# A change to a kernel

A Trainium2 kernel in Tile. Each change is traced through the code before it is run; then its result is given, and at the end why.

## The inputs

From the reference program:

~~~python
kernel_name = 'mk_conv_seq_d1_conv_nchw384_a830e4'
def setup_inputs(seed: int = 0):
    np.random.seed(seed)
    _w = jnp.asarray
    def _rec_inputs():
        import jax
        import jax.numpy as jnp
        _gk = jax.random.key(seed)
        x = -0.0005058 + 1 * jax.random.normal(jax.random.fold_in(_gk, 1), (4, 384, 48, 48), jnp.float32)
        return x
    x = _rec_inputs()
    def _L0_conv_setup():
        import jax, jax.numpy as jnp
        import numpy as np
        from jax import lax
        DIM = 384
        NUM_HEADS = 8
        HEAD_DIM = DIM // NUM_HEADS
        KS = 7
        LN_EPS = 1e-06
        BN_EPS = 1e-05
        def _layernorm(t, g, b):
            mu = jnp.mean(t, axis=-1, keepdims=True)
            var = jnp.mean(jnp.square(t - mu), axis=-1, keepdims=True)
            return (t - mu) * lax.rsqrt(var + LN_EPS) * g + b
        key = jax.random.key(seed)
        ks = jax.random.split(key, 8)
        B, C, H, W = (4, DIM, 48, 48)
        x = jax.random.normal(ks[0], (B, C, H, W), dtype=jnp.float32)
        conv_w = jax.random.normal(ks[1], (C, 1, KS, KS), dtype=jnp.float32) * (1.0 / KS)
        bn_gamma = jnp.ones((C,), jnp.float32)
        bn_beta = jnp.zeros((C,), jnp.float32)
        bn_mean = jnp.zeros((C,), jnp.float32)
        bn_var = jnp.ones((C,), jnp.float32)
        ln_gamma = jnp.ones((C,), jnp.float32)
        ln_beta = jnp.zeros((C,), jnp.float32)
        qkv_w = jax.random.normal(ks[2], (3 * C, C), dtype=jnp.float32) * C ** (-0.5)
        qkv_b = jnp.zeros((3 * C,), jnp.float32)
        proj_w = jax.random.normal(ks[3], (C, C), dtype=jnp.float32) * C ** (-0.5)
        proj_b = jnp.zeros((C,), jnp.float32)
        return dict(x=x, conv_w=conv_w, bn_gamma=bn_gamma, bn_beta=bn_beta, bn_mean=bn_mean, bn_var=bn_var, ln_gamma=ln_gamma, ln_beta=ln_beta, qkv_w=qkv_w, qkv_b=qkv_b, proj_w=proj_w, proj_b=proj_b)
    _L0_conv_all = _L0_conv_setup()
    _L0_conv_in = {k: v for k, v in _L0_conv_all.items() if k in ('conv_w', 'bn_gamma', 'bn_beta', 'bn_mean', 'bn_var', 'ln_gamma', 'ln_beta', 'qkv_w', 'qkv_b', 'proj_w', 'proj_b', )}
    del _L0_conv_all
    return {
        "x": x,
        "L0_conv_conv_w": _L0_conv_in["conv_w"],
        "L0_conv_bn_gamma": _L0_conv_in["bn_gamma"],
        "L0_conv_bn_beta": _L0_conv_in["bn_beta"],
        "L0_conv_bn_mean": _L0_conv_in["bn_mean"],
        "L0_conv_bn_var": _L0_conv_in["bn_var"],
        "L0_conv_ln_gamma": _L0_conv_in["ln_gamma"],
        "L0_conv_ln_beta": _L0_conv_in["ln_beta"],
        "L0_conv_qkv_w": _L0_conv_in["qkv_w"],
        "L0_conv_qkv_b": _L0_conv_in["qkv_b"],
        "L0_conv_proj_w": _L0_conv_in["proj_w"],
        "L0_conv_proj_b": _L0_conv_in["proj_b"],
    }
~~~

## The kernel

This version passes the check below. Parts that the changes do not touch are left out, as marked.

~~~python
from collections import deque
from contextlib import ExitStack
from itertools import chain, cycle
import concourse.bass as bass
import concourse.tile as tile
from concourse import mybir
from concourse.masks import make_identity
from concourse._compat import with_exitstack
F32 = mybir.dt.float32
AF = mybir.ActivationFunctionType
ALU = mybir.AluOpType
AX = mybir.AxisListType
P = 128
NH = 8
HD = 48
KS = 7
LN_EPS = 1e-6
BN_EPS = 1e-5
SAFE = 1e15
RG = 8
BATCH = 6
NSLOT = 12
X_SLOTS = 4, 7
# ... lines 24 to 29 stand in the diff
    tails = a[288:384].rearrange("(h c r) f -> h r c f", h=2, c=3)
    return [(0, heads[0]), (48, tails[0]), (64, heads[1]), (112, tails[1])]
@with_exitstack
def unshifted_pass(
    ctx: ExitStack,
    tc: tile.TileContext,
    x: bass.AP,
    conv_w: bass.AP,
    bn: bass.AP,
# ... lines 39 to 46 left out
    inside: bass.AP,
    judge,
):
    nc = tc.nc
    B, C, N = x.shape
    W = 48
    H = N // W
    CC = C // P
    G = RG * W
    NG = N // G
    NB = G // P
    NP = NH // 2
    KB = N // P
    SCALE = float(HD) ** -0.5
    HA = HD + 1
    NT = B * NG
    PAD = KS // 2
    const = ctx.enter_context(tc.tile_pool(name="const", bufs=1))
    big = ctx.enter_context(tc.tile_pool(name="big", bufs=1))
    work = ctx.enter_context(tc.tile_pool(name="work", bufs=2))
    dram = ctx.enter_context(tc.tile_pool(name="dram", bufs=2, space=bass.MemoryType.DRAM))
    ps_r = ctx.enter_context(tc.tile_pool(name="ps_r", bufs=2, space=bass.MemoryType.PSUM))
    ps_o = ctx.enter_context(tc.tile_pool(name="ps_o", bufs=2, space=bass.MemoryType.PSUM))
# ... lines 70 to 76 left out
    def two_banks():
        return next(either)()
    def over_chunks(a):
        return a.rearrange("p (o g) -> p o g", o=1).to_broadcast([P, CC, G])
    def load_packed(dst, src, queue=nc.sync, tails=None):
        for p0, piece in segments(src):
            by = tails if tails and p0 % 64 else queue
            by.dma_start(out=dst[p0 : p0 + piece.shape[0]], in_=piece)
    xn = {}
    def load_x(b, g):
        t = big.tile([P, CC, G], F32, tag=f"xn{g}", name=f"xn{b}_{g}")
        load_packed(t, x[b, :, g * G : (g + 1) * G])
        xn[b, g] = t
    slabs = {}
    def load_slab(b, g, tails=None):
        first, end = max(0, g * RG - PAD), min(H, (g + 1) * RG + PAD)
        t = work.tile([P, CC, (RG + 2 * PAD) * W], F32, tag="slab", name=f"slab{b}_{g}")
        load_packed(t[:, :, 0 : (end - first) * W], x[b, :, first * W : end * W], tails=tails)
        slabs[b, g] = (t, first, end)
# ... lines 96 to 101 left out
    natural = const.tile([P, CC, T0 + 3], F32, tag="natural", name="natural")
    norms = const.tile([P, 6, CC], F32, tag="norms", name="norms")
    vec = const.tile([P, CC, T0 + 3], F32, tag="vec", name="vec")
    cw, shift, gain, beta = vec[:, :, 0:T0], vec[:, :, T0], vec[:, :, T0 + 1], vec[:, :, T0 + 2]
    inv = const.tile([P, CC], F32, tag="inv", name="inv")
    neg_half = const.tile([P, CC], F32, tag="neg_half", name="neg_half")
    qk_vec = const.tile([P, 2, CC], F32, tag="qk_vec", name="qk_vec")
    vbp = const.tile([P, CC, 1], F32, tag="vbp", name="vbp")
    pb = const.tile([P, CC], F32, tag="pb", name="pb")
    ident = const.tile([P, P], F32, tag="ident", name="ident")
    mean_w = const.tile([P, P], F32, tag="mean_w", name="mean_w")
    eps = const.tile([P, 1], F32, tag="eps", name="eps")
    nc.gpsimd.memset(neg_half, -0.5)
# ... lines 115 to 120 stand in the diff
    nc.scalar.dma_start(out=taps_in, in_=conv_w)
    load_slab(0, 0)
    load_x(0, 0)
    nc.gpsimd.tensor_scalar_add(inv, norms[:, 3], BN_EPS)
    nc.gpsimd.tensor_tensor(inv, inv, neg_half, ALU.pow)
    nc.vector.tensor_copy(natural[:, :, T0 + 1 :], norms[:, 4:6].rearrange("p v c -> p c v"))
    nc.vector.tensor_mul(inv, inv, norms[:, 0])
    nc.vector.tensor_mul(natural[:, :, T0], norms[:, 2], inv)
    nc.vector.tensor_sub(natural[:, :, T0], norms[:, 1], natural[:, :, T0])
    for c in range(CC):
        nc.vector.tensor_scalar(
            natural[:, c, 0:T0], taps_in[:, c], inv[:, c : c + 1], None, ALU.mult
        )
    queues = cycle((nc.gpsimd, nc.scalar, nc.gpsimd))
    for c in range(CC):
        for r, n, first in ((0, HD, 0), (64, HD, 1), (48, 16, 6), (112, 16, 7)):
            head = first + 2 * c if first < 6 else first
            ch = head * HD + (16 * c if first >= 6 else 0)
            while n:
                part = min(n, P - ch % P)
                next(queues).dma_start(
                    out=vec[r : r + part, c, :],
                    in_=natural[ch % P : ch % P + part, ch // P, :],
                )
                r, n, ch = r + part, n - part, ch + part
    w_qk = const.tile([P, CC, 2, CC, P], F32, tag="w_qk", name="w_qk")
    w_v = const.tile([P, CC, C], F32, tag="w_v", name="w_v")
    w_o = const.tile([P, CC, C], F32, tag="w_o", name="w_o")
    diagonals = [
        work.tile([P, 2, C], F32, tag="pt", name="pt", bufs=5) for _ in range(-(-PE_TAPS // 6))
    ]
    staged = [
        big.tile([P, CC, C], F32, tag=f"k{NG - 1 - i}", name=f"staged{i}") for i in range(2)
    ]
    load_packed(w_v, qkv_wT[:, 2 * C :])
    load_packed(staged[1], qkv_wT[:, C : 2 * C])
    load_packed(staged[0], qkv_wT[:, 0:C])
    load_x(0, 1)
    for g in range(2, NG):
        load_x(0, g)
    with nc.allow_non_contiguous_dma(reason="a few vectors, once"):
        for j in range(2):
            r = 64 * j
            nc.gpsimd.dma_start(out=qk_vec[r : r + HD], in_=qk_b[j, :, :, 0:CC])
            for c in range(CC):
                nc.gpsimd.dma_start(
                    out=qk_vec[r + HD : r + 64, :, c], in_=qk_b[j, 16 * c : 16 * c + 16, :, CC]
                )
        load_packed(vbp, v_b.rearrange("o c -> c o"), nc.gpsimd)
    nc.gpsimd.dma_start(out=pb, in_=proj_b)
    load_packed(w_o, proj_wT)
    loads.close()
    taps = sorted(range(KS * KS), key=lambda t: (abs(t // KS - PAD), abs(t % KS - PAD)))
    accs = {}
    def window(slab, a, g, first, end, c, tap):
        dy, dx = tap // KS - PAD, tap % KS - PAD
        r0, r1 = max(g * RG, -dy), min((g + 1) * RG, H - dy)
        c0, c1 = max(0, -dx), min(W, W - dx)
        if r0 >= r1:
            return None
        img = slab[:, c, : (end - first) * W].rearrange("p (h w) -> p h w", w=W)
        a = a.rearrange("p (h w) -> p h w", w=W)
        return (
            img[:, r0 + dy - first : r1 + dy - first, c0 + dx : c1 + dx],
            a[:, r0 - g * RG : r1 - g * RG, c0:c1],
        )
    def conv_ops(t):
        b, g = divmod(t, NG)
        if t + 1 < NT:
            load_slab(*divmod(t + 1, NG))
        slab, first, end = slabs[b, g]
        acc = work.tile([P, CC, G], F32, tag="acc", name=f"acc{t}", bufs=3)
# ... lines 193 to 212 stand in the diff
        for i, tap in enumerate(taps[:PE_TAPS]):
            nc.scalar.mul(diagonal(i), ident, cw[:, 0, tap : tap + 1])
    first_sum = accumulator()[:, 0, :G]
    coming_products = deque(enumerate(taps[:PE_TAPS]))
    def first_products(n):
        slab, first, end = slabs[0, 0]
        for _ in range(n):
            i, tap = coming_products.popleft()
            src, part = window(slab, first_sum, 0, first, end, 0, tap)
            nc.tensor.matmul(
                part, lhsT=diagonal(i), rhs=src, start=i == 0, stop=i == PE_TAPS - 1
            )
    def norm_slots(t):
        return (6, 9) if t else (8, 10)
    def spare(t, s, half):
# ... lines 228 to 234 stand in the diff
        if g:
            time -= {(2, 0): 0.7, (4, 1): 1.4}.get((s, half), 0.0)
        if t == 0:
            time -= {(7, 1): 1.1, (8, 1): 1.4, (9, 1): 1.1, (11, 0): 5.0}.get((s, half), 0.0)
        elif t + 1 < NT:
            time -= {(5, 1): 2.3, (6, 1): 2.2, (7, 1): 2.3, (9, 0): 0.4, (10, 0): 4.5}.get(
# ... lines 241 to 258 stand in the diff
    due = [
        (points.index(("slot", t - 1, norm_slots(t - 1)[0], 0)), t * each) for t in range(1, NT)
    ]
    share = {}
    def plan(done):
        done = float(done)
        given = round(done)
        for i, point in enumerate(points):
            ahead = [(sum(room[i:end]), n - done) for end, n in due if end > i]
            rate = max((n / time for time, n in ahead[: 2 * NG]), default=0.0)
            done += rate * room[i]
            share[point] = round(done) - given
            given = round(done)
    def convolve(*point):
        for _ in range(share[point]):
            next(stream)
    few = G // 32
    def spread(s):
        return s.rearrange("p (k i) -> p k i", i=1).to_broadcast([P, few, 32])
    class Norm:
        def __init__(self, src):
            self.src = src
            self.buf = work.tile([P, CC, G], F32, tag="sq", name="sq")
        def squares(self):
            nc.scalar.activation(self.buf, self.src, AF.Square)
        def square_jobs(self):
            for c in range(CC):
                yield lambda c=c: nc.scalar.activation(
                    self.buf[:, c, :], self.src[:, c, :], AF.Square
                )
        def add(self, src):
            nc.vector.tensor_add(self.buf[:, 0, :], src[:, 0, :], src[:, 1, :])
            nc.vector.tensor_add(self.buf[:, 0, :], self.buf[:, 0, :], src[:, 2, :])
        def sum(self):
            self.add(self.src)
        def sum_squares(self):
            self.add(self.buf)
        def mean(self):
            self.m = two_banks()[:, 0, :G]
            nc.tensor.matmul(self.m, lhsT=mean_w, rhs=self.buf[:, 0, :], start=True, stop=True)
        def mean_kept(self):
# ... lines 300 to 302 left out
            nc.scalar.copy(self.m, m)
        def mean_of(self, src):
            self.m = two_banks()[:, 0, :G]
            project(self.m, lambda c: mean_w, lambda c: src[:, c, :])
        def centre(self):
            nc.vector.tensor_sub(self.src, self.src, over_chunks(self.m))
        def root(self):
            y, u = self.buf[:, 1, :], self.buf[:, 2, :]
            nc.scalar.activation(u, self.m, AF.Ln, bias=eps)
            nc.scalar.activation(y, u, AF.Exp, scale=-0.5)
            nc.scalar.activation(u, y, AF.Square)
        def newton(self):
            y, u = self.buf[:, 1, :], self.buf[:, 2, :]
            nc.vector.scalar_tensor_tensor(u, self.m, eps, u, ALU.add, ALU.mult)
            nc.vector.scalar_tensor_tensor(u, u, -1.0, y, ALU.add, ALU.mult)
            nc.vector.scalar_tensor_tensor(y, u, -0.5, y, ALU.mult, ALU.add)
            return over_chunks(y)
        def out(self):
            part = work.tile([P, few], F32, tag="part", name="part")
            parts = dram.tile([32, 4, few], F32, tag="parts", name="parts")
            self.four = work.tile([P, 4 * few], F32, tag="four", name="four")
            nc.vector.transpose(self.buf[:, 1, :], self.buf[:, 0, :])
            nc.vector.tensor_reduce(
                part, self.buf[:, 1, :].rearrange("p (k i) -> p k i", i=32), AX.X, ALU.add
            )
            nc.sync.dma_start(out=parts.rearrange("i q k -> q i k"), in_=part)
            nc.sync.dma_start(
# ... lines 330 to 332 left out
                .to_broadcast([4, 32, 4 * few]),
            )
        def few_in(self):
            self.v = work.tile([P, few], F32, tag="few", name="few")
            nc.vector.tensor_reduce(
                self.v, self.four.rearrange("p (q k) -> p k q", k=few), AX.X, ALU.add
            )
        def few_centre(self):
# ... lines 341 to 343 left out
            nc.vector.scalar_tensor_tensor(
                self.src, over_chunks(m), -1.0 / C, self.src, ALU.mult, ALU.add
            )
        def few_variance(self):
            self.few_in()
            nc.vector.tensor_scalar(self.v, self.v, 1.0 / C, LN_EPS, ALU.mult, ALU.add)
        def few_root(self):
            self.y = work.tile([P, few], F32, tag="few_y", name="few_y")
            self.u = work.tile([P, few], F32, tag="few_u", name="few_u")
            nc.scalar.activation(self.u, self.v, AF.Ln)
            nc.scalar.activation(self.y, self.u, AF.Exp, scale=-0.5)
            nc.scalar.activation(self.u, self.y, AF.Square)
        def few_newton(self):
            u, y = self.u, self.y
            nc.vector.tensor_mul(u, u, self.v)
            nc.vector.scalar_tensor_tensor(u, u, -1.0, y, ALU.add, ALU.mult)
            nc.vector.scalar_tensor_tensor(y, u, -0.5, y, ALU.mult, ALU.add)
            nc.vector.transpose(self.buf[:, 2, :], spread(y))
            return over_chunks(self.buf[:, 2, :])
        def scale(self, rs):
            nc.vector.tensor_mul(self.src, self.src, rs)
    def project(dst, weights, src, n=G):
        for c in range(CC):
            nc.tensor.matmul(dst, lhsT=weights(c), rhs=src(c), start=c == 0, stop=c == CC - 1)
    def gather_tails(dst, src):
        for c in range(CC):
            for r in (0, 64):
                nc.sync.dma_start(
                    out=dst[r + 16 * c : r + 16 * c + 16], in_=src[r + HD : r + 64, c, :]
                )
    keys, values = {}, {}
    def from_x(b, g, before=None, ao=None):
        src = xn[b, g]
# ... lines 377 to 384 left out
        def value(blk, r):
            project(
                r[:, :C],
                lambda c: src[:, c, blk * P : (blk + 1) * P],
                lambda c: w_v[:, c, :],
            )
            yield
            nc.scalar.copy(v[:, blk, :, 0:HD], r[:, :C].rearrange("p (h d) -> p h d", d=HD))
            yield
        def key(u, r):
            project(r[:, :G], lambda c: w_qk[:, c, 1, u, :], lambda c: src[:, c, :])
            yield
            nc.scalar.activation(
                k[:, u, :], r[:, :G], AF.Identity, bias=qkb[:, 1, u : u + 1]
# ... lines 399 to 401 left out
            yield
        def query(u, r):
            project(r[:, :G], lambda c: w_qk[:, c, 0, u, :], lambda c: src[:, c, :])
            queries_of_group.append(r)
            yield
            if u == CC - 1:
                for i, q in enumerate(queries_of_group):
                    nc.scalar.activation(
                        src[:, i, :], q[:, :G], AF.Identity, bias=qkb[:, 0, i : i + 1]
                    )
            yield
        def output(co, r):
            project(r[:, :G], lambda c: w_o[:, c, co * P : (co + 1) * P], lambda c: ao[:, c, :])
            yield
            finish(before, co, r[:, :G])
            yield
        todo = [(value, i) for i in range(NB)] + [(key, i) for i in range(CC)]
        todo += [(query, i) for i in range(CC)]
        if ao is not None:
            todo += [(output, i) for i in range(CC)]
        while todo:
            r = two_banks()
            steps = [f(i, r[:, j, :]) for j, (f, i) in enumerate(todo[:2])]
            todo = todo[2:]
            for step in steps + steps:
# ... lines 427 to 456 stand in the diff
    def scale_rows(i, c):
        heads = staged[i][:, c, 0:288].rearrange("p (u h d) -> p u h d", h=2, d=HD)
        tails = staged[i][:, c, 288:384].rearrange("p (h u r) -> p h u r", h=2, r=16)
        for h in range(2):
# ... lines 461 to 471 stand in the diff
        for co in range(CC):
            project(
                m[:, co : co + 1],
                lambda c: w_o[:, c, co * P : (co + 1) * P],
                lambda c: vbp[:, c, :],
            )
        added = const.tile([P, CC], F32, tag="inv", name="added")
        nc.scalar.copy(added, m)
        nc.vector.tensor_add(pb, pb, added)
    queries = {}
    def local_end(t, rs):
        acc = accs[t]
        nc.vector.tensor_mul(acc, acc, rs)
    def query_end(t):
        acc = accs.pop(t)
        q = xn[divmod(t, NG)]
        q3 = work.tile([P, G], F32, tag="qt", name=f"qt{t}")
        queries[t] = q, q3
        for c in range(CC):
            nc.vector.scalar_tensor_tensor(
                q[:, c, :], acc[:, c, :], gain[:, c : c + 1], q[:, c, :], ALU.mult, ALU.add
            )
        gather_tails(q3, q)
    outputs = {}
    ended = []
    def pair_out():
        if not ended:
            return
        t, p, sums = ended[0]
        if p == 0:
            ao = work.tile([P, CC, G], F32, tag="ao", name=f"ao{t}")
            ao3 = work.tile([P, G], F32, tag="aot", name=f"aot{t}", bufs=1)
            den = dram.tile([NH, G], F32, tag="den", name=f"den{t}")
            outputs[t] = ao, ao3, den
        ao, ao3, den = outputs[t]
        dst = ao[:, p, :] if p < CC else ao3
        nc.scalar.copy(dst[0 : 64 + HA], sums[0 : 64 + HA, 0, :G])
    def pair_add():
        if not ended:
            return
        t, p, sums = ended.pop()
        ao, ao3, den = outputs[t]
        dst = (ao[:, p, :] if p < CC else ao3)[0 : 64 + HA]
        nc.vector.tensor_add(dst, sums[0 : 64 + HA, 1, :G], dst)
        for j in range(2):
            r = 64 * j
            nc.sync.dma_start(out=den[2 * p + j : 2 * p + j + 1], in_=dst[r + HD : r + HA])
        if p == NP - 1:
            for c in range(CC):
                for r in (0, 64):
                    nc.sync.dma_start(
                        out=ao[r + HD : r + 64, c, :], in_=ao3[r + 16 * c : r + 16 * c + 16]
                    )
    def divide(t):
        few = NH * G // P
        rd = work.tile([P, few], F32, tag="rd", name="rd")
        rb = work.tile([P, CC, G], F32, tag="rb", name="rb", bufs=1)
        rden = dram.tile([NH, G], F32, tag="rden", name=f"rden{t}")
        nc.sync.dma_start(out=rd, in_=outputs[t][2].rearrange("h (k f) -> (h k) f", f=few))
        nc.vector.reciprocal(rd, rd)
        for bound, op in ((SAFE, ALU.is_le), (1 / SAFE, ALU.is_ge)):
            nc.vector.scalar_tensor_tensor(inside, rd, bound, inside, op, ALU.mult)
        nc.sync.dma_start(out=rden.rearrange("h (k f) -> (h k) f", f=few), in_=rd)
        heads = rden[0:6].rearrange("(c h) n -> h c n", h=2)
        for j in range(2):
            r = 64 * j
            last = rden[6 + j : 7 + j].rearrange("o (x n) -> o x n", x=1)
            nc.sync.dma_start(
                out=rb[r : r + HD], in_=heads[j : j + 1].to_broadcast([HD, CC, G])
            )
            nc.sync.dma_start(out=rb[r + HD : r + 64], in_=last.to_broadcast([16, CC, G]))
        return rb
    residuals = {}
    def load_residual(t):
        b, g = divmod(t, NG)
        xr = work.tile([P, CC, G], F32, tag="xr", name=f"xr{t}")
        nc.sync.dma_start(
            out=xr, in_=x[b, :, g * G : (g + 1) * G].rearrange("(c p) n -> p c n", p=P)
        )
        residuals[t] = xr
    held = {}
    def hold(t):
        held[t] = dram.tile([P, CC, G], F32, tag=f"held{t % NG}", name=f"held{t}", bufs=1)
        nc.sync.dma_start(out=held[t], in_=outputs[t][0])
    def fetch(t):
# ... lines 557 to 569 stand in the diff
    jobs = deque()
    weighing = deque()
    sums = None
    def score(t, p, kb):
        q, q3 = queries[t]
        k, k3 = keys[t // NG, kb // NB]
        blk = kb % NB
        r = ring()
        for j in range(2):
            rows = slice(64 * j, 64 * j + HD)
            kk, qq = (k[rows, p, :], q[rows, p, :]) if p < CC else (k3[rows], q3[rows])
# ... lines 581 to 588 left out
        pt = work.tile([P, 2, G], F32, tag="pt", name="pt", bufs=5)
        nc.scalar.activation(pt, r[:, :, :G], AF.Exp, scale=SCALE)
# ... lines 591 to 593 left out
    def weigh():
# ... lines 595 to 598 left out
        for i, h in enumerate(halves):
            for j in range(2):
                first = (kb % NB * NH + 2 * p + j) * HA
                nc.tensor.matmul(
                    sums[halves[j], i, :G],
                    lhsT=values[t // NG, kb // NB][h, first : first + 64],
# ... lines 605 to 622 left out
    stream = chain(*(conv_ops(t) for t in range(NT)))
    n_first = 0
    def convolve_first(n):
        nonlocal n_first
        n_first += n
        for _ in range(n):
            next(stream)
    def add_products():
        a = accs[0][:, 0, :]
# ... lines 632 to 695 stand in the diff
        if g == 0 and b:
            rest()
            pair_out()
            pair_add()
            load_x(b, NG - 1)
            norms_x = {}
            for gk in range(NG):
# ... lines 703 to 709 stand in the diff
                if new is not None:
                    norms_x[gk] = Norm(xn[b, new])
                    norms_x[gk].sum()
                    norms_x[gk].out()
                next(making)
                if old:
                    old.few_variance()
                    old.few_root()
                if gk == 1:
                    query_end(t)
                    rb = divide(t - 1)
                if gk == 2:
                    last_ao = outputs[t - 1][0]
                    nc.vector.tensor_mul(last_ao, last_ao, rb)
                convolve("kv", t, gk, 1)
                next(making)
                convolve("kv", t, gk, 2)
                if new is not None:
                    norms_x[gk].few_centre()
                    norms_x[gk].squares()
                next(making)
                convolve("kv", t, gk, 3)
                if old:
                    old.scale(old.few_newton())
                next(making)
                convolve("kv", t, gk, 4)
                if new is not None:
                    norms_x[gk].sum_squares()
                    norms_x[gk].out()
                next(making)
                if gk < NG - 2:
# ... lines 741 to 747 stand in the diff
            if s % (KB // BATCH) == 0:
                pair_out()
# ... lines 750 to 763 stand in the diff
                local_end(t + 1, norm.few_newton() if t else norm.newton())
                if g < NG - 1:
                    query_end(t + 1)
            if coming and s == X_SLOTS[0] + 1:
                jobs.extend(norm_x.square_jobs())
            if following and s == first + 1:
                jobs.extend(norm.square_jobs())
            if coming and s == X_SLOTS[1]:
                norm_x.few_variance()
            if t and following and s == second:
                norm.few_variance()
# ... lines 775 to 777 left out
            if t == 0 and s in (first, second):
                norm.mean_kept()
# ... lines 780 to 782 left out
            if coming and s == X_SLOTS[1]:
                norm_x.few_root()
            if following and s == second:
                norm.few_root() if t else norm.root()
            if s == first and t == 0:
                norm.centre()
            convolve("slot", t, s, 1)
            if coming and s == X_SLOTS[0]:
                norm_x.few_centre()
            if t and following and s == first:
                norm.few_centre()
            if s == OUT_SLOT and g:
                ao = outputs[t - 1][0]
# ... lines 796 to 802 stand in the diff
                norm_x.sum_squares()
                norm_x.out()
            if following and s == first - 1:
                norm = Norm(accs[t + 1])
                norm.sum()
                if t:
                    norm.out()
            if following and s == first + 1:
                norm.sum_squares()
                if t:
                    norm.out()
    rest()
    pair_out()
# ... lines 816 to 840 stand in the diff
    with tc.tile_pool(name="keep", bufs=1) as keep:
        inside = keep.tile([P, few], F32, tag="inside", name="inside")
        outside = keep.tile([P, few], F32, tag="outside", name="outside")
        ones = keep.tile([P, 1], F32, tag="ones_col", name="ones_col")
        total = keep.tile([1, 1], F32, tag="total", name="total")
        flag = keep.tile([1, 1], mybir.dt.int32, tag="flag", name="flag")
        counts = []
        nc.vector.memset(inside, 1.0)
        nc.vector.memset(ones, 1.0)
        def count(m):
            nc.vector.tensor_scalar(outside, inside, 0.5, None, ALU.is_lt)
            counts.append(m[0:1, :few])
            nc.tensor.matmul(counts[0], lhsT=ones, rhs=outside, start=True, stop=True)
# ... lines 854 to 861 stand in the diff
def shifted_pass(
    ctx: ExitStack,
    tc: tile.TileContext,
    x: bass.AP,
    conv_w: bass.AP,
    bn: bass.AP,
    ln: bass.AP,
    ln_pair: bass.AP,
# ... lines 870 to 875 left out
):
    nc = tc.nc
    B, C, N = x.shape
    W = 48
    H = N // W
    CC = C // P
    G = RG * W
    NG = N // G
    NB = G // P
    NP = NH // 2
    KB = N // P
    SCALE = float(HD) ** -0.5
    HA = HD + 1
    KP = 64 + HA
    const = ctx.enter_context(tc.tile_pool(name="const", bufs=1))
    work = ctx.enter_context(tc.tile_pool(name="work", bufs=2))
    kv = ctx.enter_context(tc.tile_pool(name="kv", bufs=NG + 1))
    ps_s = ctx.enter_context(tc.tile_pool(name="ps_s", bufs=2, space=bass.MemoryType.PSUM))
    ps_o = ctx.enter_context(tc.tile_pool(name="ps_o", bufs=1, space=bass.MemoryType.PSUM))
    ps_m = ctx.enter_context(tc.tile_pool(name="ps_m", bufs=3, space=bass.MemoryType.PSUM))
# ... lines 896 to 898 left out
    def load_x(b):
        t = const.tile([P, CC, N], F32, tag="x", name=f"x{b}")
        for c in range(CC):
            nc.sync.dma_start(out=t[:, c, :], in_=x[b, c * P : (c + 1) * P, :])
        x_tiles[b] = t
    load_x(0)
    ident = const.tile([P, P], F32, tag="ident", name="ident")
    make_identity(nc, ident)
    neg_half = const.tile([P, NB], F32, tag="neg_half", name="neg_half")
    nc.gpsimd.memset(neg_half, -0.5)
    def load(name, src, shape):
        t = const.tile(shape, F32, tag=name, name=name)
        nc.scalar.dma_start(out=t, in_=src)
        return t
    cw = load("cw", conv_w, [P, CC, KS * KS])
# ... lines 914 to 916 left out
    vb = load("vb", v_b.to_broadcast([P, C]), [P, C])
    ln_p = const.tile([P, 2, NP], F32, tag="ln_p", name="ln_p")
    qkb = const.tile([P, 2, NP], F32, tag="qkb", name="qkb")
    nc.gpsimd.memset(ln_p, 0.0)
    nc.gpsimd.memset(qkb, 0.0)
    ones = const.tile([1, NP], F32, tag="ones", name="ones")
    nc.gpsimd.memset(ones, 1.0)
    for j in range(2):
        r = 64 * j
        nc.scalar.dma_start(out=ln_p[r : r + HD], in_=ln_pair[j])
        nc.scalar.dma_start(out=qkb[r : r + HD], in_=qk_b[j])
        nc.scalar.dma_start(out=qkb[r + HD : r + HA, 1, :], in_=ones)
    nc.vector.tensor_add(qkb[:, 0, :], qkb[:, 0, :], ln_p[:, 1, :])
    w_qk = const.tile([P, CC, 2, NH, 64], F32, tag="w_qk", name="w_qk")
    w_v = const.tile([P, CC, C], F32, tag="w_v", name="w_v")
    w_o = const.tile([P, CC, C], F32, tag="w_o", name="w_o")
    nc.gpsimd.memset(w_qk, 0.0)
    for c in range(CC):
        rows = qkv_wT[c * P : (c + 1) * P, :]
        for i in (1, 0):
            nc.scalar.dma_start(
                out=w_qk[:, c, i, :, 0:HD],
                in_=rows[:, i * C : (i + 1) * C].rearrange("p (h d) -> p h d", d=HD),
            )
        nc.scalar.dma_start(out=w_v[:, c, :], in_=rows[:, 2 * C :])
        nc.scalar.dma_start(out=w_o[:, c, :], in_=proj_wT[c * P : (c + 1) * P, :])
    inv = const.tile([P, CC], F32, tag="inv", name="inv")
    shift = const.tile([P, CC], F32, tag="shift", name="shift")
# ... lines 945 to 980 left out
    def x_normalized(b, g):
        xs = x_tiles[b]
        kept = {}
        def dst(xt, blk):
# ... lines 985 to 990 left out
        for c in range(CC):
# ... lines 992 to 996 left out
            nc.scalar.activation(
# ... lines 998 to 1000 left out
                bias=ln_sb[:, 1, c : c + 1],
                scale=ln_sb[:, 0, c : c + 1],
# ... lines 1003 to 1042 left out
    taps = sorted(range(KS * KS), key=lambda t: t != KS * KS // 2)
    queries, residuals = {}, {}
    def q_part(b, g):
# ... lines 1046 to 1049 left out
        acc = work.tile([P, CC, G], F32, tag="acc", name="acc", bufs=1)
        for c in range(CC):
            img = xs[:, c, :].rearrange("p (h w) -> p h w", w=W)
            a = acc[:, c, :].rearrange("p (h w) -> p h w", w=W)
            for t in taps:
# ... lines 1055 to 1059 left out
                src = img[:, r0 + dy : r1 + dy, c0 + dx : c1 + dx]
                dst = a[:, r0 - g * RG : r1 - g * RG, c0:c1]
# ... lines 1062 to 1095 left out
    def max_part(b, g, p):
        q = queries[b, g][p]
        part = work.tile([P, 2 * NB, NG], F32, tag="part", name="part")
# ... lines 1099 to 1114 left out
        nc.vector.tensor_reduce(neg, part, AX.X, ALU.max, negate=True)
# ... lines 1116 to 1126 left out
    outputs = {}
    def pair_output(b, g, p, osb):
        if p == 0:
            outputs[b, g] = work.tile([P, NB, NH, HD], F32, tag="ao", name="ao", bufs=1)
        ao = outputs[b, g]
# ... lines 1132 to 1147 left out
    def group_output(b, g):
        ao = outputs.pop((b, g))
# ... lines 1150 to 1161 left out
        for co in range(CC):
# ... lines 1163 to 1189 left out
    def finish():
        while behind:
            advance(1)
    def attention(b, g, p, ahead, units):
# ... lines 1194 to 1207 left out
        last = None
        for kb in range(KB):
# ... lines 1210 to 1226 left out
            last = (kb, pt)
# ... lines 1228 to 1266 left out
def kernel(**inputs):
# ... lines 1268 to 1271 left out
    B, C, H, W = x.shape
# ... lines 1273 to 1293 left out
    arrays, args = {}, []
    for name, a in laid.items():
        a = np.ascontiguousarray(a)
        arrays[f"in_{name}_dram"] = a
        args.append(
            nc.dram_tensor(
# ... lines 1300 to 1302 left out
    args.append(nc.dram_tensor("out_0_dram", (B, C, H * W), F32, kind="ExternalOutput").ap())
# ... lines 1304 to 1307 left out
~~~

## The check

Each version is built for the chip and then run in the instruction-level simulator with its race detector on. The run must end, and the outputs must be finite and agree with the reference within bounds. A version can fail by a data race, a semaphore race, a deadlock, NaN or inf, wrong values, a read of memory that it has not written, or a refusal by the build. The simulator fills memory that was never written with NaN and refuses most reads of bytes that still belong to an earlier tile. Tile gives a tile its slot at its first write; tiles of one tag take their slots in the order in which the code first writes them, while other ready work may be reordered; a deadlock over slots is found when the kernel is built.

## Change 1, to the kernel above

~~~diff
--- before.py
+++ after.py
@@ -24,6 +24,7 @@
 X_LATER = 3
 OUT_SLOT = 4
 LAG = 2
+AHEAD = 8
 PE_TAPS = 10
 def segments(a: bass.AP):
     heads = a[0:288].rearrange("(c h d) f -> h d c f", c=3, h=2)
@@ -115,6 +116,8 @@
     make_identity(nc, ident)
     nc.gpsimd.memset(mean_w, 1.0 / C)
     nc.gpsimd.memset(eps, LN_EPS)
+    one = const.tile([P, 1], F32, tag="one", name="one")
+    nc.gpsimd.memset(one, 1.0)
     nc.sync.dma_start(out=norms[:, 0:4], in_=bn)
     nc.scalar.dma_start(out=norms[:, 4:6], in_=ln)
     taps_in = big.tile([P, CC, T0], F32, tag="kt0", name="taps_in")
@@ -193,20 +196,23 @@
         accs[t] = acc
         if t == 0:
             nc.vector.memset(acc[:, 0, :], 0.0)
-        for i, tap in enumerate(taps):
-            for c in range(CC) if t or i >= PE_TAPS else range(1, CC):
-                part = window(slab, acc[:, c, :], g, first, end, c, tap)
-                if not part:
-                    continue
-                src, dst = part
-                weight = cw[:, c, tap : tap + 1]
-                if tap == taps[0]:
-                    nc.vector.tensor_scalar(
-                        dst, src, weight, shift[:, c : c + 1], ALU.mult, ALU.add
-                    )
-                else:
-                    nc.vector.scalar_tensor_tensor(dst, src, weight, dst, ALU.mult, ALU.add)
-                yield
+        order = [(tap, c) for tap in taps for c in range(CC)]
+        if t == 0:
+            mine = [(tap, 0) for tap in taps[PE_TAPS:]]
+            order = mine[:AHEAD] + [o for o in order if o[1]] + mine[AHEAD:]
+        for tap, c in order:
+            part = window(slab, acc[:, c, :], g, first, end, c, tap)
+            if not part:
+                continue
+            src, dst = part
+            weight = cw[:, c, tap : tap + 1]
+            if tap == taps[0]:
+                nc.vector.tensor_scalar(
+                    dst, src, weight, shift[:, c : c + 1], ALU.mult, ALU.add
+                )
+            else:
+                nc.vector.scalar_tensor_tensor(dst, src, weight, dst, ALU.mult, ALU.add)
+            yield
     def diagonal(i):
         return diagonals[i // 6].rearrange("p i f -> p (i f)")[:, i % 6 * P : i % 6 * P + P]
     def make_diagonals():
@@ -228,7 +234,7 @@
         b, g = divmod(t, NG)
         first, second = norm_slots(t)
         time = 3.8 - (0.7 if s % 3 == 0 and half else 0.0)
-        if b + 1 < B and g >= X_LATER:
+        if b + 1 < B and g >= later(b + 1):
             time -= {(3, 1): 2.3, (4, 1): 2.2, (5, 1): 2.3, (7, 0): 0.4, (8, 0): 2.6}.get(
                 (s, half), 0.0
             )
@@ -241,18 +247,20 @@
                 (s, half), 0.0
             )
         return max(0.3, time)
-    def spare_at_keys(g, h):
+    def later(b):
+        return X_LATER + (b == 1)
+    def spare_at_keys(b, g, h):
         time = 4.6 - {0: 0.6, 4: 1.2}.get(h, 0.0)
-        if g < NG - X_LATER:
+        if g < later(b):
             time -= {0: 2.3, 2: 2.2, 4: 2.3}.get(h, 0.0)
-        if 0 < g <= NG - X_LATER:
+        if 0 < g <= later(b):
             time -= {1: 0.4, 3: 2.6}.get(h, 0.0)
         return time - {(1, 1): 2.7, (2, 1): 1.4}.get((g, h), 0.0)
     points, room = [], []
     for t in range(NT):
         if t % NG == 0 and t:
             points += [("kv", t, g, h) for g in range(NG) for h in range(5)]
-            room += [spare_at_keys(g, h) for g in range(NG) for h in range(5)]
+            room += [spare_at_keys(t // NG, g, h) for g in range(NG) for h in range(5)]
         points += [("slot", t, s, h) for s in range(NSLOT) for h in range(2)]
         room += [spare(t, s, h) for s in range(NSLOT) for h in range(2)]
     each = CC * KS * KS
@@ -427,30 +435,39 @@
                 next(step)
             yield
     qkb = const.tile([P, 2, CC], F32, tag="qkb", name="qkb")
-    rows = [None] * CC
+    row = work.tile([P, CC, P], F32, tag="rb", name="row", bufs=1)
+    def of_row(i):
+        return slice(0, 1) if i == 2 else slice(64, 65)
     def shift_rows(some):
         r = two_banks()
+        for c in range(CC):
+            for i in some:
+                nc.tensor.matmul(
+                    r[of_row(i), i % 2, :C],
+                    lhsT=beta[:, c : c + 1],
+                    rhs=staged[i][:, c, :] if i < 2 else w_v[:, c, :],
+                    start=c == 0,
+                    stop=c == CC - 1,
+                )
+        for i in some:
+            src, dst = r[of_row(i), i % 2, :C], row[of_row(i)]
+            dst = dst.rearrange("o u (h d) -> o u h d", h=2)
+            nc.scalar.copy(
+                dst[:, :, :, 0:HD], src[:, 0:288].rearrange("o (u h d) -> o u h d", h=2, d=HD)
+            )
+            nc.scalar.copy(
+                dst[:, :, :, HD:64],
+                src[:, 288:384].rearrange("o (h u r) -> o u h r", h=2, r=16),
+            )
+    def columns(some):
+        m = two_banks()[:, 0, 0 : CC * len(some)].rearrange("p (i c) -> p i c", c=CC)
         for j, i in enumerate(some):
-            rows[i] = r[0:1, j, :C]
-            project(
-                rows[i],
-                lambda c: beta[:, c : c + 1],
-                lambda c: staged[i][:, c, :] if i < 2 else w_v[:, c, :],
-            )
-    def rows_out(some):
-        row = work.tile([P, C, CC], F32, tag="rb", name="row", bufs=1)
-        row = row.rearrange("p c n -> p (c n)")[0:1, 0 : C * len(some)]
-        row = row.rearrange("o (c n) -> o c n", n=len(some))
-        for j, i in enumerate(some):
-            nc.scalar.copy(row[:, :, j], rows[i])
-        bias = dram.tile([C, len(some)], F32, tag=f"bias{some[0]}", name="bias", bufs=1)
-        columns = const.tile(
-            [P, CC, len(some)], F32, tag=f"columns{some[0]}", name=f"columns{some[0]}"
-        )
-        nc.scalar.dma_start(out=bias.rearrange("(o c) i -> o c i", o=1), in_=row)
-        with nc.allow_non_contiguous_dma(reason="a few vectors, once"):
-            load_packed(columns, bias, nc.gpsimd)
-        return columns
+            for c in range(CC):
+                nc.tensor.matmul(
+                    m[:, j, c : c + 1], lhsT=row[of_row(i), c, :], rhs=one[of_row(i)],
+                    start=True, stop=True,
+                )
+        return m
     def scale_values():
         for c in range(CC):
             nc.scalar.mul(w_v[:, c], w_v[:, c], gain[:, c : c + 1])
@@ -461,11 +478,11 @@
             w = w_qk[:, c, i, :, 64 * h : 64 * h + 64]
             nc.scalar.mul(w[:, :, 0:HD], heads[:, :, h, :], gain[:, c : c + 1])
             nc.scalar.mul(w[:, :, HD:64], tails[:, h, :, :], gain[:, c : c + 1])
-    def key_bias(columns):
-        nc.vector.tensor_add(qkb[:, 1, :], qk_vec[:, 1, :], columns[:, :, 0])
-        nc.vector.tensor_add(vbp, vbp, columns[:, :, 1:2])
-    def query_bias(columns):
-        nc.vector.tensor_add(qkb[:, 0, :], qk_vec[:, 0, :], columns[:, :, 0])
+    def key_bias(m):
+        nc.vector.tensor_add(qkb[:, 1, :], qk_vec[:, 1, :], m[:, 0, :])
+        nc.vector.tensor_add(vbp[:, :, 0], vbp[:, :, 0], m[:, 1, :])
+    def query_bias(m):
+        nc.vector.tensor_add(qkb[:, 0, :], qk_vec[:, 0, :], m[:, 0, :])
         nc.vector.tensor_add(qkb[:, 0, :], qkb[:, 0, :], beta)
     def output_bias():
         m = ring()[:, 0, 0:CC]
@@ -557,13 +574,13 @@
         ao = work.tile([P, CC, G], F32, tag="af", name=f"af{t}")
         nc.sync.dma_start(out=ao, in_=held[t])
         return ao
-    def finish(t, co, m):
+    def finish(t, co, m, queue=nc.sync):
         b, g = divmod(t, NG)
         xr = residuals[t]
         nc.vector.scalar_tensor_tensor(
             xr[:, co, :], m, pb[:, co : co + 1], xr[:, co, :], ALU.add, ALU.add
         )
-        nc.sync.dma_start(
+        queue.dma_start(
             out=out[b, co * P : (co + 1) * P, g * G : (g + 1) * G], in_=xr[:, co, :]
         )
     halves = [slice(64 * i, 64 * i + 64) for i in range(2)]
@@ -632,64 +649,59 @@
         nc.vector.scalar_tensor_tensor(a, first_sum, shift[:, 0:1], a, ALU.add, ALU.add)
     make_diagonals()
     first_products(3)
-    convolve_first(2)
     norm = Norm(xn[0, 0])
     norm.mean_of(norm.src)
-    first_products(1)
-    shift_rows((2, 1))
-    convolve_first(4)
+    convolve_first(AHEAD)
     norm.centre()
     norm.squares()
-    columns = rows_out((1, 2))
-    convolve_first(4)
+    first_products(3)
+    shift_rows((2, 1))
+    scale_values()
+    convolve_first(12)
     norm.mean_of(norm.buf)
     norm.root()
-    shift_rows((0,))
-    first_products(6)
-    scale_values()
-    columns_q = rows_out((0,))
-    convolve_first(4)
-    norm.scale(norm.newton())
+    first_products(4)
+    m = columns((1, 2))
     for c in range(CC):
         scale_rows(1, c)
+    norm.scale(norm.newton())
+    key_bias(m)
     for g in range(NG):
         last = g == NG - 1
         making = from_x(0, g)
         next(making)
-        if g == 0:
-            scale_rows(0, 0)
-        convolve_first(10 if last else 4)
+        convolve_first(4)
+        norm = Norm(accs[0] if last else xn[0, g + 1])
+        norm.sum()
+        norm.mean()
         if g == 0:
             add_products()
-        norm = Norm(accs[0] if last else xn[0, g + 1])
-        norm.sum()
-        if g == 0:
-            key_bias(columns)
-        if last:
-            next(making)
-        norm.mean()
-        convolve_first(3)
+        convolve_first(5)
         norm.centre()
         norm.squares()
         next(making)
         if g == 0:
-            scale_rows(0, 1)
-            scale_rows(0, 2)
+            shift_rows((0,))
         convolve_first(3)
         norm.sum_squares()
         norm.mean()
         norm.root()
+        if g == 0:
+            for c in range(CC):
+                scale_rows(0, c)
         next(making)
         if g == 0:
-            query_bias(columns_q)
-        next(making)
-        next(making, None)
-        convolve_first(5 if last else 13)
+            m = columns((0,))
+        convolve_first(8 if last else 13)
         if last:
             local_end(0, norm.newton())
-            query_end(0)
         else:
             norm.scale(norm.newton())
+        if g == 0:
+            query_bias(m)
+        next(making)
+        next(making)
+    query_end(0)
     plan(n_first - (each - PE_TAPS))
     for t in range(NT):
         b, g = divmod(t, NG)
@@ -703,7 +715,7 @@
                 before = t - NG + gk
                 load_residual(before)
                 making = from_x(b, gk, before, ao if gk < NG - 1 else outputs[before][0])
-                new = X_LATER + gk if X_LATER + gk < NG else None
+                new = NG - later(b) + gk if gk < later(b) else None
                 old = norms_x.get(gk - 1)
                 next(making)
                 convolve("kv", t, gk, 0)
@@ -741,7 +753,7 @@
                     ao = fetch(before + 1)
         following = t + 1 < NT
         next_image = b + 1 < B
-        coming = next_image and g >= X_LATER
+        coming = next_image and g >= later(b + 1)
         first, second = norm_slots(t)
         for s in range(NSLOT):
             attend(t, s, 0)
@@ -750,14 +762,16 @@
             if s == 2 and g:
                 rb = divide(t - 1)
             if s == 0 and coming:
-                load_x(b + 1, g - X_LATER)
+                load_x(b + 1, g - later(b + 1))
             if s == NSLOT - 4 and g == NG - 1:
                 ao = fetch(t - g)
                 if next_image:
-                    for later in range(X_LATER, NG - 1):
-                        load_x(b + 1, later)
+                    for gx in range(NG - later(b + 1), NG - 1):
+                        load_x(b + 1, gx)
                 else:
                     load_residual(t - g)
+                    load_residual(t - g + 1)
+                    coming_ao = fetch(t - g + 1)
             if coming and s == X_SLOTS[1] + 1:
                 norm_x.scale(norm_x.few_newton())
             if following and s == second + 1:
@@ -796,7 +810,7 @@
                 nc.vector.tensor_mul(ao, ao, rb)
                 hold(t - 1)
             if coming and s == X_SLOTS[0] - 1:
-                norm_x = Norm(xn[b + 1, g - X_LATER])
+                norm_x = Norm(xn[b + 1, g - later(b + 1)])
                 norm_x.sum()
                 norm_x.out()
             if coming and s == X_SLOTS[0] + 1:
@@ -816,25 +830,30 @@
     pair_add()
     for before in range(NT - NG, NT):
         last = before == NT - 1
-        if last:
-            ao = outputs[before][0]
-            nc.vector.tensor_mul(ao, ao, rb)
-        else:
-            load_residual(before + 1)
+        if before == NT - NG + 1:
+            judge[0](two_banks()[:, 0, :])
         for co in range(CC):
             if co % 2 == 0:
                 r = two_banks()
             m = r[:, co % 2, :G]
             project(m, lambda c: w_o[:, c, co * P : (co + 1) * P], lambda c: ao[:, c, :])
-            finish(before, co, m)
+            finish(before, co, m, nc.scalar)
+        ao = coming_ao
+        if before + 3 < NT:
+            coming_ao = fetch(before + 2)
+        else:
+            coming_ao = outputs[NT - 1][0]
         if before + 2 < NT:
-            ao = fetch(before + 1)
+            load_residual(before + 2)
         if before == NT - NG:
             rb = divide(NT - 1)
         if before == NT - NG + 1:
-            judge[0](two_banks()[:, 0, :])
+            judge[1]()
         if before == NT - NG + 2:
-            judge[1]()
+            nc.vector.tensor_mul(outputs[NT - 1][0], outputs[NT - 1][0], rb)
+        if before == NT - 2:
+            n_outside = judge[2]()
+    return n_outside
 def conv_attention(tc: tile.TileContext, *args):
     nc = tc.nc
     few = NH * RG * 48 // P
@@ -854,8 +873,9 @@
         def decide():
             nc.vector.tensor_reduce(total, counts[0], AX.X, ALU.add)
             nc.vector.tensor_copy(flag, total)
-        unshifted_pass(tc, *args, inside, (count, decide))
-        n_outside = nc.values_load(flag[0:1, 0:1])
+        def read():
+            return nc.values_load(flag[0:1, 0:1])
+        n_outside = unshifted_pass(tc, *args, inside, (count, decide, read))
         with tc.If(n_outside > 0):
             shifted_pass(tc, *args)
 @with_exitstack
~~~

### Trace

1. The hunks, in order.
- `AHEAD = 8`; a new const tile `one` [P,1], memset to 1.0.
- `conv_ops`: for t = 0, chunk 0's VectorE taps are split around chunks 1 and 2.
- `spare`, `spare_at_keys`, `room`: use `later(b) = X_LATER + (b == 1)`.
- `row` (tag `rb`, bufs=1, [P,3,128]) is allocated once; `shift_rows` writes PSUM partitions 0 and 64; `columns` turns rows into columns with matmuls against `one`.
- `key_bias`, `query_bias` read PSUM `m`.
- `finish` takes a queue.
- The prologue is reordered, with new `convolve_first` counts.
- `new`, `coming`, `load_x` and `norm_x` indices use `later`; the last image prefetches a second residual and `coming_ao`.
- The tail loop is reordered; `judge` gains `read`, and `values_load` moves inside `unshifted_pass`.

2. Convolution count. Sizes: CC = 3, G = 384, NG = 6, NT = 24, each = 147. For t = 0, `mine` has 39 taps and chunks 1 and 2 have 98, so 137 = `each - PE_TAPS`. For g = 0 and dy = -3, r0 = 3 < r1 = 8, so no window is empty. The prologue takes 8 + 12 + 5×(4+5+3+13) + (4+5+3+8) = 20 + 125 + 20 = 165 yields. All 137 precede `local_end(0, ...)`. But `norm = Norm(accs[0])` is built in trip g = 5 after 145 + 4 = 149 yields, which also exceeds 137, so `accs[0]` is complete. `plan(165 - 137)` starts at 28. Chunk 0 begins from `memset(acc[:, 0, :], 0.0)`, and `taps[0]` is absent from `mine`, so nothing overwrites it. Chunks 1 and 2 begin with `taps[0]`, since the filter keeps the order. `first_products` gives 3 + 3 + 4 = 10, all before `add_products()`.

3. `row` is shared: `of_row(2)` is partition 0, `of_row(1)` and `of_row(0)` are both partition 64. Does row 0 destroy row 1 before it is used? `columns((1, 2))` is issued before the g loop, and `shift_rows((0,))` comes in trip g = 0. The tile's access history orders the overwrite after those matmul reads. The two copies fill columns 0:48 and 48:64 of each 64-half, so all 128 columns per chunk are written. `w_v` is read by `shift_rows((2, 1))` before `scale_values()` scales it, which is the order needed.

4. PSUM in `shift_rows((2, 1))`. For i = 2, the output is `r[0:1, 0, :384]`; for i = 1, it is `r[64:65, 1, :384]`. The groups interleave over c, each with its own `start`, but sit in different banks and quadrants. The Trainium skill, PSUM — Partial Sum Buffer, confines the cleared bits to the bank and the quadrants written, so neither start disturbs the other. Output partition 64 is a legal column position.

5. PSUM in `columns((1, 2))`. `m` is bank 0 of the `two_banks()` tile, columns 0 to 5. For j = 0 (i = 1), `lhsT=row[64:65, c, :]` and `rhs=one[64:65]` write columns 0, 1, 2 on all 128 partitions. For j = 1 (i = 2), `lhsT=row[0:1, c, :]` and `rhs=one[0:1]` write columns 3, 4, 5. Each is start and stop, so cleared bits leave the data intact. The Trainium skill, TensorE: Matmul & The Clock Gate, takes the row tile from the operands' start partition. With K = 1, these are row tiles 64 and 0 of one tiling mode. The third matmul (row tile 64, column 2) and the fourth (row tile 0, column 3) are neighbours on TensorE and write the same bank in all four quadrants. What orders them? The columns are disjoint, so no data dependence exists. Tile gives two TensorE instructions on one bank queue order only, which does not suffice across row tiles. The Trainium skill, PSUM — Partial Sum Buffer, says different row tiles may not access one bank at once and software must synchronise them; at 1 to 2 columns the sums come out silently wrong. The inputs of i = 2 were copied by ScalarE before those of i = 1, so no semaphore wait falls between the third and fourth matmul. The loop has no line that separates them. This is a bank conflict between unordered writes. `columns((0,))` uses row tile 64 alone and is clear of it.

6. Lifetimes of `m`. After `columns((1, 2))` no `two_banks()` call occurs before `key_bias(m)`. After `columns((0,))`, `norm.newton()` reads `self.m` and `query_bias(m)` follows, ahead of the next `next(making)`. `from_x` has 9 items in trip 0, hence 5 yields: the pairs are (v0,v1), (v2,k0), (k1,k2), (q0,q1), (q2). `scale_rows(0, c)` and `query_bias` come before the fourth `next`, which holds the first query. `key_bias` precedes the first key. `norm.m` and `m` are both live in trip 0; the helpers behind `either` stand in omitted lines 70 to 76.

7. Indices under `later`. For b + 1 = 1, later = 4: `coming` holds at g = 4, 5 and loads groups 0, 1; at g = 5 `range(2, 5)` loads 2, 3, 4, and `load_x(b, 5)` loads the last. `new = 2 + gk` for gk < 4 normalises 2 to 5. Group 2 is scaled at gk = 1, before its use at gk = 2; group 5 is scaled at gk = 4. For later = 3 the numbers equal the old ones. Tags `xn0` and `xn1` are reloaded at g = 4, 5, after their queries were consumed.

8. The tail, before = 18 to 23. Before the loop, `af` holds 18 and 19 and `xr` holds 18 and 19, two slots each. Trip 18 projects, then fetches 20 and loads residual 20 into released slots. Trip 20 fetches 22. Trip 21 has 24 < 24 false, so `coming_ao = outputs[23][0]`, and `ao` is 22. Trip 22 sets `ao` to `outputs[23]`, which was multiplied by `rb` in trip 20, after `divide(23)` in trip 18. `held[19]` was written at t = 20, ahead of its fetch at t = 23. `judge[0]` in trip 19 follows the last `divide`; `counts[0]` is read by `judge[1]` at the end of that trip, after two further `two_banks()` calls, which needs three live tiles from the pools behind `either`. `values_load` in trip 22 follows `decide`.

9. Weighing. Steps 2, 3, 4, 7 and 8 close on printed lines. The slot demand in steps 6 and 8 rests on omitted lines and is not counted. The fault of step 5 lies in the prologue, is present on every schedule, and comes before any output is formed. The forecast is a failure by PSUM bank conflict between the row-tile-64 and row-tile-0 matmuls in `columns((1, 2))`.

Verdict before the run: it fails with a data race (chance of passing: 17 in 100).

### Result

The version failed with a data race.

~~~text
PsumBankConflict: PSUM bank conflict (core 0): PE WRITE(r_284) and the earlier PE WRITE(r_284) both use PSUM bank 2, partitions 0-31, and nothing orders them: the earlier instruction is PE instruction #25 and engine PE is only synchronized with PE instructions through #15. PSUM collision: two Tensor Engine matmuls from different row tiles (stationary operands at SBUF partitions 64 and 0, tiling mode 32x128) write the same PSUM bank quadrant (partitions 0-127 and 0-127) without ordering. The PE array runs different row tiles of one tiling mode concurrently; on trn2 this is NRT error 1004 (PSUM_COLLISION) at 4 or more fp32 columns per matmul and silently wrong sums at 1-2 columns.
Prior Instruction I-287 :  PE Matmult out=[dt.float32@r_284_set+2:[[1024, 128], [1, 1]]] in=[dt.float32@one_105_set+64:[[1, 1], [1, 1]], dt.float32@row_208_set+24832:[[384, 1], [1, 128]]] start_tensor_calc=True stop_tensor_calc=True tile_size=(32, 128) tile_position=(64, 0) 
Current Instruction I-288 :  PE Matmult out=[dt.float32@r_284_set+3:[[1024, 128], [1, 1]]] in=[dt.float32@one_105_set:[[1, 1], [1, 1]], dt.float32@row_208_set:[[384, 1], [1, 128]]] start_tensor_calc=True stop_tensor_calc=True tile_size=(32, 128) tile_position=(0, 0) 
~~~

## Trying a fix

Step 5 found this: I-287 (column 2, row tile 64) and I-288 (column 3, row tile 0) are its third and fourth matmuls in `columns((1, 2))`, both in bank 2 of `r_284`. A repair must give each row tile its own bank; `columns((0,))` uses only one.

~~~diff
--- before.py
+++ after.py
@@ -461,5 +461,5 @@
             )
     def columns(some):
-        m = two_banks()[:, 0, 0 : CC * len(some)].rearrange("p (i c) -> p i c", c=CC)
+        m = two_banks()[:, :, 0:CC]
         for j, i in enumerate(some):
             for c in range(CC):
~~~

`m[:, j, c : c + 1]` now lies in bank j of the same two-bank tile, so row tiles 64 and 0 never share a bank. `key_bias` and `query_bias` keep their indices and read only written columns. Tile count and slot size stay the same, and the message comes from a run, so the build had accepted the slots. The risk is a later fault, in the reordered prologue or tail, that this one hid. Chance of passing: 83 in 100.

The patched version passed the check.

The run confirms that the patched version passes every part of the check; it was not run on a chip. The patch cures the fault and gives up nothing: no order is added, and the matmuls stay. The cause's "A repair must give each row tile its own bank" is too strong: ordering the two row tiles, or starting both rows at one partition, would do as well. `columns((0,))` needs no mending. The cause's "bank 2 of `r_284`" should read PSUM bank 2: within the two-bank tile `r_284` it is bank 0, as step 5 has it.

## Why change 1 failed

The rule is the one that step 5 cites: different row tiles may not access one bank at the same time, and software must synchronise them. Before the change no such pair arose here: `shift_rows` contracted over all 128 partitions, and `rows_out` turned rows into columns by DMA. A chip would be exposed too: at one column per matmul the message gives silently wrong sums, here in the key and value biases.

The trace in hindsight. Step 5 decided it, by naming the third and fourth matmuls in one bank. Its remark on the order of the ScalarE copies was an inference about waits; the message confirms only that nothing orders the pair.

One clause of step 8 overstates: the `two_banks()` calls of trip 19 do not need three live tiles, because the tile taken at `co` = 0 has its last reader in `finish` for `co` = 1 and can be released before the tile of `co` = 2 is written, so two live tiles suffice.

Steps 6 and 8 left the slot demand of `two_banks()` open, as the helpers behind `either` stand in left-out lines. The patched version keeps every one of those calls and passes, so the slots suffice.

To carry over. When a change issues matmuls with small K whose operands start at different SBUF partitions, list the bank and quadrants that each row tile writes. Disjoint columns of one bank and TensorE queue order do not separate row tiles; a bank each, or a synchronisation, does.
